# A change to a kernel

A Trainium2 kernel in raw Bass. Each change is traced through the code before it is run; then its result is given, and at the end why.

## The inputs

The reference program's inputs, by name, type and shape:

~~~text
L0_attn_x: float32 [4, 512, 512]
L0_attn_Wq: float32 [512, 2048]
L0_attn_Wk: float32 [512, 2048]
L0_attn_Wv: float32 [512, 2048]
L0_attn_Wproj: float32 [2048, 512]
L0_attn_q_rms_w: float32 [128]
L0_attn_k_rms_w: float32 [128]
L0_attn_subln_w: float32 [128]
L0_ffn_w_router: float32 [512, 8]
L0_ffn_w_fc: float32 [8, 512, 512]
L0_ffn_w_proj: float32 [8, 512, 512]
~~~

## The kernel

This version passes the check below. Parts that the changes do not touch are left out, as marked.

~~~python
from contextlib import ExitStack
import numpy as np
import concourse.bass as bass
from concourse import mybir
dt = mybir.dt
F32, F32R = dt.float32, dt.float32r
ALU = mybir.AluOpType
ACT = mybir.ActivationFunctionType
AX = mybir.AxisListType
P = 128
B, T, C = 4, 512, 512
H, D = 16, 128
EPS = 1e-5
NT = B * T // P
TB = T // P
CT = C // P
HG = 4
# ... lines 18 to 23 stand in the diff
SLOT_TILES = 2 * NT + E - 1
REGION_TILES = NT + 1
SPARE_TILE = E * REGION_TILES
CLEAR_STEPS = NT - 3
CLEARED = SLOT_TILES // CLEAR_STEPS
EARLY_PADS = 3
WB = 24
RAW = 8
W_ROUNDS = NHG * CT
def proj_block(s):
    return (s % 3) * CT + s // 3 if s < 3 * CT else s
def expert_block(e):
    return (CT + FT) * ((e + 2) % 3)
def one(ap):
    return ap.rearrange("p o c -> p (o c)")
def rows_of(ap):
    return ap.rearrange("o p c -> (o p) c")
def attention_phase(nc, sem, x_t, w_all, qk_w, consts, y_scratch, ident, w_raw, w_hi, w_lo, early_loaded, subln_d, subln, yn):
    ident_d, dist_d, slopes_d = consts
    y_of_tile = y_scratch[1:1 + NHG * NT, :, :].rearrange("(g t) p c -> t p g c", g=NHG)
    ctx = ExitStack()
# ... lines 45 to 52 stand in the diff
        x_raw = sb("x_raw", [P, 2, CT * P])
        x_hi = sb("x_hi", [P, 2, CT * P], F32R)
        x_lo = sb("x_lo", [P, 2, CT * P], F32R)
        kt_hi = sb("kt_hi", [P, 2, HG, T], F32R)
        kt_lo = sb("kt_lo", [P, 2, HG, T], F32R)
# ... lines 58 to 72 stand in the diff
        least = small[:, 36:40]
        row_sum = small[:, 40:48]
        def ps(name):
            return ctx.enter_context(nc.psum_tensor(name, [P, GW], F32))
        k_ps, q_ps, v_ps = ps("k_ps"), ps("q_ps"), ps("v_ps")
        kt_ps, qt_ps = ps("kt_ps"), ps("qt_ps")
        score_ps, prob_ps, y_ps = ps("score_ps"), ps("prob_ps"), ps("y_ps")
        const_loaded = sem("const_loaded")
        x_loaded = [sem("x_loaded0"), sem("x_loaded1")]
        w_loaded, w_first = sem("w_loaded"), [sem(f"w_first{m}") for m in range(3)]
        k_first = [sem(f"k_first{c}") for c in range(CT)]
        w_rounded, w_ready = sem("w_rounded"), sem("w_ready")
        x_rounded, x_ready = sem("x_rounded"), sem("x_ready")
        k_projected, q_projected, v_projected = sem("k_projected"), sem("q_projected"), sem("v_projected")
        k_squared, q_squared, y_squared = sem("k_squared"), sem("q_squared"), sem("y_squared")
        k_summed, q_summed, y_summed = sem("k_summed"), sem("q_summed"), sem("y_summed")
        k_rstd, q_rstd, y_rstd = sem("k_rstd"), sem("q_rstd"), sem("y_rstd")
        k_normed, q_normed, y_normed = sem("k_normed"), sem("q_normed"), sem("y_normed")
        k_turned, q_turned = sem("k_turned"), sem("q_turned")
        k_rounded, q_rounded = sem("k_rounded"), sem("q_rounded")
        k_ready, q_ready, v_ready = sem("k_ready"), sem("q_ready"), sem("v_ready")
# ... lines 94 to 99 stand in the diff
        its = NHG * B
        def w_block(group_parity, m, c):
            return group_parity * 3 * CT + m * CT + c
        def raw_block(it, m):
            return ((it + 1) % 2) * CT + m
        FIRST = ((1, 0), (0, CT), (2, 0))
        last_it = its - 1
        @block.sync
        def _(sp):
            for b in range(2):
                sp.nop(nofuse=True).then_inc(y_stored[b], 16)
            first = w_all[0:CT, :, :].rearrange("c p (m j) -> m p c j", m=3)
# ... lines 112 to 120 left out
            sp.dma_start(dist[:, :], dist_d).then_inc(const_loaded, 16)
            sp.dma_start(slopes[:, :], slopes_d).then_inc(const_loaded, 16)
# ... lines 123 to 129 left out
            def body(it, last):
                sp.wait_ge(w_ready, it * 3 + 3 * (CT - 1) + 1)
                sp.dma_start(w_raw[:, bass.ds(raw_block(it, 0), 3), :].rearrange("p m j -> p (m j)"),
                             rows_of(w_all[bass.ds(it + CT, 1), :, :])).then_inc(w_loaded, 16)
                for i in range(TB):
                    if last and i == 1:
                        sp.wait_ge(w_ready, last_it * 3 + 3 * CT)
                        sp.wait_ge(y_stored[1], 16 * (((NHG - 1) * NT + 1) // 2 + 2))
                        sp.dma_start(w_raw[:, CT:2 * CT, :], y_of_tile[0]).then_inc(early_loaded, 16)
                    if not last:
                        sp.wait_ge(x_ready, it * TB + i + 3)
                        sp.dma_start(x_raw[:, i % 2, :], rows_of(x_t[bass.ds((it * TB + i + 4) % NT, 1), :, :]))\
                            .then_inc(x_loaded[i % 2], 16)
                    sp.wait_ge(y_normed, it * TB + i + 1)
                    sp.dma_start(rows_of(y_scratch[bass.ds(it * TB + i, 1), :, :]),
                                 yn[:, i % 2, :]).then_inc(y_stored[i % 2], 16)
            with sp.Fori(0, last_it) as it:
                body(it, False)
            body(last_it, True)
            sp.wait_ge(y_normed, its * TB + 1)
            sp.dma_start(y_scratch[its * TB, :, :], yn[:, 0, :]).then_inc(y_stored[0], 16)
        @block.scalar
        def _(act):
            def square(out, src, projected, count, done):
                if projected is not None:
                    act.wait_ge(projected, count)
                nc.scalar.activation(out[:, :, 0:D], src[:, :].rearrange("p (h d) -> p h d", h=HG), ACT.Square,
                                     scale=float(D) ** -0.5).then_inc(done, 1)
            def round_x(parity, loaded):
                act.wait_ge(x_loaded[parity], loaded)
                nc.scalar.activation(x_hi[:, parity, :], x_raw[:, parity, :], ACT.Copy).then_inc(x_rounded, 1)
            def round_k(parity, i, count):
                act.wait_ge(k_turned, count)
# ... lines 163 to 171 stand in the diff
                nc.scalar.activation(one(vs[:, bass.ds(parity, 1), i, :]), v_ps[:, :], ACT.Copy)\
                    .then_inc(v_ready, 1)
            def round_first(m, at):
                for c in range(CT):
                    if m == 1:
                        act.wait_ge(k_first[c], 16)
                    else:
                        act.wait_ge(w_first[m], 16)
                    nc.scalar.activation(w_hi[:, w_block(0, m, c), :], w_raw[:, at + c, :], ACT.Copy)\
                        .then_inc(w_rounded, 1)
            act.wait_ge(set_up, 1)
            for sq in (ksq, qsq):
                nc.scalar.activation(sq[:, :, D], half[:, :], ACT.Copy, scale=-2 * EPS).then_inc(set_up, 1)
            round_x(0, 16)
            round_first(*FIRST[0])
            round_first(*FIRST[1])
            square(ksq, k_ps, k_projected, 1, k_squared)
            round_x(1, 16)
            square(qsq, q_ps, q_projected, 1, q_squared)
# ... lines 191 to 197 stand in the diff
            square(ysq, y_ps, None, 0, y_squared)
            def body(it, last):
                for i in range(TB):
                    n = it * TB + i
                    width = P * (i + 1)
                    nxt, nxt_i = (it % 2, i + 1) if i < TB - 1 else ((it + 1) % 2, 0)
                    ahead = not (last and i == TB - 1)
                    def softmax(h):
                        act.wait_ge(logits_ready, n * HG + h + 1)
                        nc.scalar.activation(prob[:, 0:width], logit[:, 0:width], ACT.Exp, scale=-1.0,
                                             bias=least[:, h:h + 1],
                                             accum_out=row_sum[:, (i % 2) * HG + h:(i % 2) * HG + h + 1])\
                            .then_inc(probs_ready, 1)
                    def keep_prob_t(h):
                        act.wait_ge(probs_turned, n * HG + h + 1)
                        nc.scalar.activation(prob_t[:, 0:width], prob_ps[:, 0:width], ACT.Copy)\
# ... lines 214 to 218 left out
                    if not (last and i >= 2):
                        round_x(i % 2, it * 32 + 16 * (i // 2 + 2))
                    softmax(1)
                    if ahead:
                        square(qsq, q_ps, q_projected, n + 2, q_squared)
                    keep_prob_t(1)
                    if i < 3:
                        act.wait_ge(w_loaded, it * 16 + 16)
                        nc.scalar.activation(
                            one(w_hi[:, bass.ds(w_block((it // CT + 1) % 2, i, it % CT), 1), :]),
                            one(w_raw[:, bass.ds(raw_block(it, i), 1), :]), ACT.Copy).then_inc(w_rounded, 1)
                    softmax(2)
                    if ahead:
                        round_k(nxt, nxt_i, n + 2)
# ... lines 233 to 239 stand in the diff
                    now_half = slice((i % 2) * HG, (i % 2 + 1) * HG)
                    act.wait_ge(probs_ready, n * HG + HG)
                    nc.scalar.activation(ysq[:, :, D], row_sum[:, now_half], ACT.Square, scale=EPS ** 0.5)
                    square(ysq, y_ps, y_done, n + 1, y_squared)
            with act.Fori(0, last_it) as it:
                body(it, False)
            body(last_it, True)
        @block.gpsimd
        def _(pool):
            def rstd(ms, r, summed, ready, count):
                pool.wait_ge(summed, count)
                nc.gpsimd.tensor_tensor(r, ms, half[:, :], ALU.pow).then_inc(ready, 1)
            def rstd_y(count):
                rstd(y_ms, y_r, y_summed, y_rstd, count)
            def rstd_kq(count):
                rstd(k_ms, k_r, k_summed, k_rstd, count)
                rstd(q_ms, q_r, q_summed, q_rstd, count)
            def body(it, last):
                for i in range(TB):
                    rstd_y(it * TB + i + 1)
                    if not (last and i == TB - 1):
                        rstd_kq(it * TB + i + 2)
            pool.wait_ge(set_up, 5)
            rstd_kq(1)
            with pool.Fori(0, last_it) as it:
                body(it, False)
            body(last_it, True)
            rstd_y(its * TB + 1)
        @block.vector
        def _(dve):
            def heads(ap):
                return ap.rearrange("p (h d) -> p h d", h=HG)
            def row_means(sq, ms, squared, count, done):
                dve.wait_ge(squared, count)
                nc.vector.tensor_reduce(ms, sq[:, :, :], AX.X, ALU.add).then_inc(done, 1)
            def normalise(out, src, r, ready, count, done):
                dve.wait_ge(ready, count)
                nc.vector.tensor_tensor(heads(out), heads(src[:, :]),
                                        r.unsqueeze(2).to_broadcast([P, HG, D]), ALU.mult).then_inc(done, 1)
            def split_x(parity, count):
# ... lines 280 to 290 stand in the diff
                          for t in (kt_hi, kt_lo))
                nc.vector.tensor_tensor(lo, kt_ps[:, :].rearrange("p (h t) -> p h t", h=HG), hi, ALU.subtract)\
                    .then_inc(k_ready, 1)
            nc.vector.memset(half[:, :], -0.5).then_inc(set_up, 1)
            nc.vector.memset(y_ps[:, :], 0.0).then_inc(set_up, 1)
            nc.vector.memset(row_sum, 1.0).then_inc(set_up, 1)
            def split_first(s, m, at):
                for c in range(CT):
                    dve.wait_ge(w_rounded, s * CT + c + 1)
                    blk = w_block(0, m, c)
                    nc.vector.tensor_tensor(w_lo[:, blk, :], w_raw[:, at + c, :], w_hi[:, blk, :],
                                            ALU.subtract).then_inc(w_ready, 1)
            split_x(0, 1)
            split_first(0, *FIRST[0])
            split_first(1, *FIRST[1])
            dve.wait_ge(const_loaded, 64)
            nc.vector.tensor_tensor(q_scale[:, :], qkw[:, 0:1], qkw[:, 1:2], ALU.mult).then_inc(scale_set, 1)
            dve.wait_ge(scale_set, 1)
            nc.vector.tensor_scalar(q_scale[:, :], q_scale[:, :], -float(D) ** -0.5, None, ALU.mult)\
                .then_inc(scale_set, 1)
            row_means(ksq, k_ms, k_squared, 1, k_summed)
            split_x(1, 2)
            row_means(qsq, q_ms, q_squared, 1, q_summed)
# ... lines 314 to 327 stand in the diff
                for i in range(TB):
                    n = it * TB + i
                    width = P * (i + 1)
                    nxt, nxt_i = (it % 2, i + 1) if i < TB - 1 else ((it + 1) % 2, 0)
                    ahead = not (last and i == TB - 1)
                    def logits(h):
                        dve.wait_ge(scored, n * HG + h + 1)
                        dve.nop(nofuse=True)
                        nc.vector.tensor_tensor_reduce(
                            out=logit[:, 0:width], in0=score_ps[:, 0:width],
                            in1=bias[:, h, T - width:T], scale=1.0, scalar=3e38,
                            op0=ALU.add, op1=ALU.min, accum_out=least[:, h:h + 1]).then_inc(logits_ready, 1)
                    logits(0)
                    row_means(ysq, y_ms, y_squared, n + 1, y_summed)
                    dve.wait_ge(y_stored[i % 2], it * 32 + 16 * (i // 2 + 1))
                    normalise(yn[:, i % 2, :], y_ps, y_r, y_rstd, n + 1, y_normed)
                    if ahead:
                        row_means(ksq, k_ms, k_squared, n + 2, k_summed)
                    logits(1)
                    if ahead:
                        normalise(kn[:, :], k_ps, k_r, k_rstd, n + 2, k_normed)
                    if not (last and i >= 2):
                        split_x(i % 2, n + 3)
                    if ahead:
                        row_means(qsq, q_ms, q_squared, n + 2, q_summed)
                    logits(2)
                    if ahead:
# ... lines 355 to 373 stand in the diff
            row_means(ysq, y_ms, y_squared, its * TB + 1, y_summed)
            dve.wait_ge(y_stored[0], 16 * (its * TB // 2 + 1))
            normalise(yn[:, 0, :], y_ps, y_r, y_rstd, its * TB + 1, y_normed)
        @block.tensor
        def _(pe):
            def project(out, m, x_buf, parity, first=0, last=3 * CT):
                for s in range(first, last):
                    c, part = divmod(s, 3)
                    xs = (x_hi, x_hi, x_lo)[part][:, x_buf, c * P:(c + 1) * P]
                    ws = one((w_hi, w_lo, w_hi)[part][:, bass.ds(w_block(parity, m, c), 1), :])
                    mm = nc.tensor.matmul(out[:, :], xs, ws, start=(s == 0), stop=(s == 3 * CT - 1))
                return mm
            def turn(out, src, done):
                for h in range(HG):
                    mm = nc.tensor.transpose(out[:, h * P:(h + 1) * P], src[:, h * D:(h + 1) * D], ident[:, :])
                mm.then_inc(done, 1)
            pe.wait_ge(set_up, 5)
            pe.wait_ge(x_ready, 1)
            for s, ((m, _), out, done) in enumerate(zip(FIRST, (k_ps, q_ps, v_ps),
                                                          (k_projected, q_projected, v_projected))):
                if s == 2:
                    pe.wait_ge(const_loaded, 64)
# ... lines 396 to 402 stand in the diff
                mm.then_inc(done, 1)
            def body(it, last):
                for i in range(TB):
                    n = it * TB + i
                    now = it % 2
                    xb = (i + 1) % 2
                    wp = (it // B) % 2 if i < TB - 1 else ((it + 1) // B) % 2
# ... lines 410 to 422 stand in the diff
                        for j in range(i + 1):
                            mm = nc.tensor.transpose(prob_ps[:, j * P:(j + 1) * P], prob[:, j * P:(j + 1) * P],
                                                     ident[:, :])
                        mm.then_inc(probs_turned, 1)
                    def attend(h):
                        pe.wait_ge(prob_t_ready, n * HG + h + 1)
                        for j in range(i + 1):
                            mm = nc.tensor.matmul(
                                y_ps[:, h * D:(h + 1) * D], prob_t[:, j * P:(j + 1) * P],
                                one(vs[:, bass.ds(now, 1), j, h * D:(h + 1) * D]),
# ... lines 433 to 438 stand in the diff
                        pe.wait_ge(x_ready, n + 2)
                        if i == TB - 1:
                            pe.wait_ge(w_ready, it * 3 + (CT + 1) * 3)
                        project(k_ps, 1, xb, wp).then_inc(k_projected, 1)
                    turn_probs(0)
                    score(1)
                    if ahead:
                        project(q_ps, 0, xb, wp).then_inc(q_projected, 1)
                    pe.wait_ge(v_ready, n + 1)
                    pe.wait_ge(y_normed, n + 1)
                    attend(0)
                    turn_probs(1)
                    score(2)
                    if ahead:
                        pe.wait_ge(k_normed, n + 2)
                        turn(kt_ps, kn, k_turned)
                        project(v_ps, 2, xb, wp, 0, 4)
                    attend(1)
                    turn_probs(2)
                    score(3)
# ... lines 459 to 465 stand in the diff
                        project(v_ps, 2, xb, wp, 8, 12).then_inc(v_projected, 1)
                    attend(3).then_inc(y_done, 1)
            with pe.Fori(0, last_it) as it:
                body(it, False)
            body(last_it, True)
    def wait_for_y(engine):
        engine.wait_ge(y_stored[0], 16 * (its * TB // 2 + 2))
        engine.wait_ge(y_stored[1], 16 * (its * TB // 2 + 1))
    return wait_for_y
def token_steps(engine, step):
    for s in (0, 1):
# ... lines 477 to 486 left out
def residual_phase(nc, sem, y_scratch, w_last, subln, early_loaded, wait_for_y, x_d, w_router, route_consts, w_experts,
# ... lines 488 to 491 left out
    with ctx:
        def sb(name, shape, dtype=F32):
            return ctx.enter_context(nc.sbuf_tensor(name, shape, dtype))
        w_r = sb("w_r", [P, CT, E])
        before = sb("before", [P, P])
        experts = sb("experts", [P, E])
        run = sb("run", [P, E])
        y_raw = sb("y_raw", [P, 2, NHG, GW])
        yt_hi = sb("yt_hi", [P, NHG, GW], F32R)
        yt_lo = sb("yt_lo", [P, NHG, GW], F32R)
# ... lines 502 to 527 left out
        both = sb("both", [P, E], dt.bfloat16)
# ... lines 529 to 533 left out
        turn_ps = [ps(f"turn_ps{g}") for g in range(NHG)]
# ... lines 535 to 554 left out
        y_tiles = y_scratch[1:1 + NHG * NT, :, :].rearrange("(g t) p c -> t p g c", g=NHG)
# ... lines 556 to 558 left out
        LAST = NHG - 1
        def tile_of(tiles, t):
            return tiles[t] if isinstance(t, int) else rows_of(tiles[bass.ds(t, 1), :, :])
        @block.sync
        def _(sp):
            def load_y(t, b):
                src = y_tiles[t] if isinstance(t, int) else \
                    y_tiles[bass.ds(t, 1), :, :, :].rearrange("o p g c -> (o p) g c")
# ... lines 567 to 577 left out
            def step(s, b, h):
                if not before_step(s, 1) and not (isinstance(s, int) and s >= NT - 2):
                    sp.wait_ge(y_turned, s * NHG + NHG)
# ... lines 581 to 583 left out
                if not before_step(s, 1) and not (isinstance(s, int) and s == NT - 1):
                    sp.wait_ge(summed, s)
                    sp.nop(nofuse=True)
                    load_x(s + 1, 1 - b)
                if s_between(s, 1, CLEAR_STEPS):
                    dst = y_slots[:, (s - 1) * CLEARED:s * CLEARED, :] if isinstance(s, int) else \
                        y_slots[:, bass.ds((s - 1) * CLEARED, CLEARED), :]
                    sp.dma_start(dst, zeros[:, :].unsqueeze(1).to_broadcast([P, CLEARED, C])).then_inc(y_cleared, 16)
# ... lines 592 to 598 left out
        def _(act):
            def round_y(g, count):
                act.wait_ge(y_turned, count)
                nc.scalar.activation(yt_hi[:, g, :], turn_ps[g][:, :], ACT.Copy, scale=subln[:, 0:1])\
                    .then_inc(yt_rounded, 1)
            def keep_x1(t, b):
                act.wait_ge(x1_turned, t + 1)
                nc.scalar.activation(x1_t[:, :], x1_ps[:, :], ACT.Copy).then_inc(x1_t_ready, 1)
                out = x1[:, t, :] if isinstance(t, int) else one(x1[:, bass.ds(t, 1), :])
                nc.scalar.activation(out, x1_now[:, b, :], ACT.Copy).then_inc(x1_kept, 1)
            act.wait_ge(early_loaded, 32)
            for g in range(NHG):
# ... lines 611 to 615 left out
            def step(s, b, h):
                for g in range(NHG):
                    if not (isinstance(s, int) and s == NT - 1):
                        round_y(g, s * NHG + NHG + g + 1)
# ... lines 620 to 624 left out
        def _(pool):
            def load_expert(m):
                part = slice(expert_block(0) + m * CT, expert_block(0) + (m + 1) * CT)
                src = w_experts[0, :, m * CT * F:(m + 1) * CT * F].rearrange("p (c f) -> p c f", c=CT)
                pool.dma_start(w_hi[:, part, :], src).then_inc(we_loaded[m], 16)
# ... lines 630 to 636 left out
            pool.wait_ge(y_turned, NHG)
# ... lines 638 to 645 left out
            def dispatch(t, b):
                pool.wait_ge(slots_ready, t + 1)
                pool.nop(nofuse=True)
                for j in range(2):
                    pool.indirect_dma_start(slots_x, bass.IndirectOffsetOnAxis(ap=slot_now[:, b, j:j + 1], axis=0),
# ... lines 651 to 669 left out
        def _(dve):
            def split_y(g, count):
                dve.wait_ge(yt_rounded, count)
                nc.vector.scalar_tensor_tensor(yt_lo[:, g, :], turn_ps[g][:, :], subln[:, 0:1],
                                               yt_hi[:, g, :], ALU.mult, ALU.subtract).then_inc(yt_ready, 1)
            def add_residual(t, b, loaded):
# ... lines 676 to 681 left out
                dve.nop(nofuse=True)
                nc.vector.bn_aggr(mean_var[:, :], stats[:, :]).then_inc(var_ready, 1)
            def layernorm(t, b, sent):
# ... lines 685 to 690 left out
                nc.vector.tensor_scalar(x1_now[:, b, :], res[:, :], mean_var[:, 0:1], rstd[:, 0:1],
                                        ALU.subtract, ALU.mult).then_inc(x1_ready, 1)
            def choose(t):
# ... lines 694 to 696 left out
                dve.nop(nofuse=True)
                nc.vector.max(best[:, :], logits[:, :]).then_inc(best_found, 1)
                dve.wait_ge(best_found, t + 1)
                dve.nop(nofuse=True)
                nc.vector.max_index(best_at[:, :], best[:, :], logits[:, :]).then_inc(best_placed, 1)
                out = gap[:, t:t + 1] if isinstance(t, int) else gap[:, bass.ds(t, 1)]
# ... lines 703 to 706 left out
                nc.vector.tensor_tensor(taken[:, :, :], experts[:, :].unsqueeze(1).to_broadcast([P, 2, E]),
                                        choice[:, :].unsqueeze(2).to_broadcast([P, 2, E]), ALU.is_equal)\
# ... lines 709 to 711 left out
            def place(t, b):
# ... lines 713 to 717 left out
                nc.vector.tensor_tensor(pick[:, :, :], taken[:, :, :],
                                        next_slot[:, :].unsqueeze(1).to_broadcast([P, 2, E]), ALU.mult)\
# ... lines 720 to 724 left out
                out = slot[:, t, :] if isinstance(t, int) else one(slot[:, bass.ds(t, 1), :])
                nc.vector.tensor_copy(out, slot_f[:, :])
            def slot_tables():
# ... lines 728 to 734 left out
                then(nc.vector.tensor_tensor(over[:, :, :], run[:, :].unsqueeze(2).to_broadcast([P, E, NT]),
                                             floors[:, :].rearrange("p (e t) -> p e t", e=E), ALU.is_gt))
                then(nc.vector.tensor_reduce(n_tiles[:, :], over[:, :, :], AX.X, ALU.add))
                then(nc.vector.tensor_tensor_scan(end_tile[:, :], ones[:, 0:E], n_tiles[:, :], 0.0,
                                                  ALU.mult, ALU.add))
                tile_numbers = tiles[:, :].rearrange("p (k e) -> p k e", e=E)
                then(nc.vector.tensor_tensor(past[:, :, :], tile_numbers,
                                             end_tile[:, :].unsqueeze(1).to_broadcast([P, SLOT_TILES, E]), ALU.is_ge))
                then(nc.vector.tensor_tensor(past_n[:, :, :], past[:, :, :],
                                             n_tiles[:, :].unsqueeze(1).to_broadcast([P, SLOT_TILES, E]), ALU.mult))
# ... lines 745 to 747 left out
                then(nc.vector.scalar_tensor_tensor(place_f[:, :], owner_f[:, :], float(REGION_TILES), start_f[:, :],
                                                    ALU.mult, ALU.add))
# ... lines 750 to 759 left out
            for g in range(NHG):
# ... lines 761 to 767 left out
            dve.nop(nofuse=True).then_inc(run_ready, 1)
            nc.vector.tensor_copy(before_b[:, :], before[:, :]).then_inc(set_up, 1)
            def step(s, b, h):
# ... lines 771 to 775 left out
                if turning:
                    split_y(0, s * NHG + NHG + 1)
                if not before_step(s, 1):
                    layernorm(s - 1, 1 - b, None if before_step(s, 3) else 32 * h - 32 + 32 * b)
                if turning:
                    split_y(1, s * NHG + NHG + 2)
                    split_y(2, s * NHG + NHG + 3)
                if not before_step(s, 1):
                    choose(s - 1)
                if turning:
                    split_y(3, s * NHG + NHG + 4)
# ... lines 787 to 794 left out
        def _(pe):
            def turn_y(src, g):
                for h in range(HG):
                    mm = nc.tensor.transpose(turn_ps[g][:, h * P:(h + 1) * P],
                                             src[:, h * P:(h + 1) * P], ident[:, :])
                mm.then_inc(y_turned, 1)
            def project(b, g):
                for h in range(HG):
                    for part in range(3):
                        ys = (yt_hi, yt_hi, yt_lo)[part][:, g, h * P:(h + 1) * P]
                        ws = (w_hi, w_lo, w_hi)[part][:, proj_block(g * HG + h), :]
                        mm = nc.tensor.matmul(out_ps[b][:, :], ys, ws, start=(g == h == part == 0),
                                              stop=(g == NHG - 1 and h == HG - 1 and part == 2))
                return mm
            def turn_x1(t, b):
                pe.wait_ge(x1_ready, t + 1)
                for c in range(CT):
                    mm = nc.tensor.transpose(x1_ps[:, c * P:(c + 1) * P], x1_now[:, b, c * P:(c + 1) * P], ident[:, :])
                mm.then_inc(x1_turned, 1)
            def route(t):
                pe.wait_ge(x1_t_ready, t + 1)
                for c in range(CT):
                    mm = nc.tensor.matmul(router_ps[:, 0:E], x1_t[:, c * P:(c + 1) * P], w_r[:, c, :],
                                          start=(c == 0), stop=(c == CT - 1))
                mm.then_inc(routed, 1)
# ... lines 820 to 824 left out
            for g in range(NHG):
                turn_y(w_raw[:, CT + g, :], g)
            def step(s, b, h):
                for g in range(NHG):
                    pe.wait_ge(yt_ready, s * NHG + g + 1)
                    if before_step(s, 1) and g == LAST:
                        pe.wait_ge(wp_ready, HG)
                    mm = project(b, g)
                    if g == NHG - 1:
                        mm.then_inc(projected, 1)
# ... lines 835 to 852 left out
def expert_phase(nc, sem, w_experts, slots_x, slots_y, y_cleared, out_d, tables, shared):
# ... lines 854 to 856 left out
    with ctx:
        def sb(name, shape, dtype=F32):
            return ctx.enter_context(nc.sbuf_tensor(name, shape, dtype))
# ... lines 860 to 867 left out
        part = sb("part", [P, 2, 2, NT])
# ... lines 869 to 877 left out
        RB = 6
# ... lines 879 to 923 left out
        def _(sp):
            for b in range(2):
                sp.nop(nofuse=True).then_inc(yo_stored[b], 16)
            def load(k, b):
                at = sp.value_load(from_tile[0:1, k:k + 1] if isinstance(k, int) else from_tile[0:1, bass.ds(k, 1)],
                                   min_val=0, max_val=SPARE_TILE)
                return lambda: sp.dma_start(xs[:, b, :], rows_of(x_slots[bass.ds(at, 1), :, :]))\
# ... lines 931 to 946 left out
            def slot_step(k, b, h):
                if more(k, 4):
                    start = load(k + 4, b)
                if more(k, 4):
                    sp.wait_ge(xs_turned, k + 3)
                    sp.nop(nofuse=True)
                    start()
                sp.wait_ge(yo_ready, k + 1)
                sp.nop(nofuse=True)
                out = y_slots[k] if isinstance(k, int) else rows_of(y_slots[bass.ds(k, 1), :, :])
# ... lines 957 to 965 left out
        def _(pool):
            def load_and_split(e, end):
                blk = expert_block(e)
                src = w_experts[e] if isinstance(e, int) else rows_of(w_experts[bass.ds(e, 1), :, :])
# ... lines 970 to 972 left out
                if end is not None:
                    pool.wait_ge(down_done, end)
                    pool.nop(nofuse=True)
                hi = w_hi[:, blk:blk + WT, :] if isinstance(e, int) else w_hi[:, bass.ds(blk, WT), :]
                pool.dma_start(hi.rearrange("p s f -> p (s f)"), src).then_inc(we_loaded, 16)
                pool.wait_ge(we_loaded, 16 * e)
                for s in range(WT):
                    hi, lo = (w[:, blk + s, :] if isinstance(e, int) else one(w[:, bass.ds(blk + s, 1), :])
# ... lines 981 to 988 left out
            with pool.Fori(3, E) as e:
                end = pool.value_load(end_i[0:1, bass.ds(e - 3, 1)], min_val=1, max_val=SLOT_TILES)
# ... lines 991 to 995 left out
            pool.nop(nofuse=True)
            for t in range(NT):
                pool.indirect_dma_start(first_rows(t), None, slots_y,
                                        bass.IndirectOffsetOnAxis(ap=slot_y[:, 0, t:t + 1], axis=0))\
# ... lines 1000 to 1002 left out
            def gather(t):
                if t >= GB:
                    pool.wait_ge(summed, t - GB + 1)
                pool.indirect_dma_start(w_raw[:, t % GB, :], None, slots_y,
                                        bass.IndirectOffsetOnAxis(ap=slot_y[:, 1, t:t + 1], axis=0))\
# ... lines 1008 to 1011 left out
            for t in range(NT):
                if t + GB - 1 < NT:
                    gather(t + GB - 1)
                if t % 2 == 1 and t < NT - 2 or t >= NT - 2:
                    n = 2 if t < NT - 2 else 1
                    part = slice((t + 1 - n) % RB, (t + 1 - n) % RB + n)
                    pool.wait_ge(var_biased, t + 1)
                    nc.gpsimd.tensor_tensor(rstd[:, part], var_eps[:, part], half[:, 0:n], ALU.pow)\
                        .then_inc(rstd_ready, n)
        @block.scalar
        def _(act):
            act.nop(nofuse=True).then_inc(hid_ready, 1)
            nc.scalar.activation(gate[:, 1, :], gap[:, :], ACT.Exp).then_inc(gap_exp, 1)
            def round_x(b, count):
                act.wait_ge(xs_turned, count)
# ... lines 1027 to 1045 left out
            for t in range(NT):
# ... lines 1047 to 1050 left out
                nc.scalar.activation(fin[:, b, :], res[:, q, :], ACT.Identity, scale=rstd[:, q:q + 1],
                                     bias=minus_mean[:, q:q + 1]).then_inc(fin_ready, 1)
        @block.vector
        def _(dve):
# ... lines 1055 to 1061 left out
            then(nc.vector.tensor_tensor(beyond[:, :, :], all_slots.unsqueeze(2).to_broadcast([P, 2 * NT, E - 1]),
                                         bases[:, 1:E].unsqueeze(1)
                                         .to_broadcast([P, 2 * NT, E - 1]), ALU.is_gt))
            then(nc.vector.tensor_scalar(shrink[:, :], n_tiles[:, 0:E - 1], -float(REGION_TILES), float(P),
                                         ALU.add, ALU.mult))
            then(nc.vector.tensor_tensor(beyond[:, :, :], beyond[:, :, :],
                                         shrink[:, :].unsqueeze(1).to_broadcast([P, 2 * NT, E - 1]), ALU.mult))
# ... lines 1069 to 1079 left out
            then(nc.vector.tensor_tensor(gate[:, 1, :], gate[:, 1, :], gate[:, 0, :], ALU.mult))
            for j in range(2):
                nc.vector.tensor_tensor(part[:, j, 0, :], gate[:, 0, :], lower[:, j, :], ALU.mult)
                op = nc.vector.tensor_tensor(part[:, j, 1, :], gate[:, 1, :], lower[:, 1 - j, :], ALU.mult)
            then(op)
            nc.vector.tensor_tensor(gate[:, :, :], part[:, :, 0, :], part[:, :, 1, :], ALU.add).then_inc(gates_known, 1)
            def split_x(b, count):
                dve.wait_ge(xt_rounded, count)
                nc.vector.tensor_tensor(xt_lo[:, b, :], xt_ps[b][:, :], xt_hi[:, b, :], ALU.subtract)\
                    .then_inc(xt_ready, 1)
            def square(b, count):
                dve.wait_ge(relu_done, count)
                nc.vector.tensor_tensor(hid[:, b, :], relu[:, :], relu[:, :], ALU.mult).then_inc(hid_ready, 1)
# ... lines 1093 to 1105 left out
            def scale_mean(t):
                q = t % RB
                dve.wait_ge(rstd_ready, t + 1)
                nc.vector.scalar_tensor_tensor(minus_mean[:, q:q + 1], mean_var[:, q, 0:1], -1.0, rstd[:, q:q + 1],
                                               ALU.mult, ALU.mult).then_inc(mean_ready, 1)
            dve.wait_ge(first_gathered, 16 * NT)
            for t in range(NT):
                nc.vector.scalar_tensor_tensor(x1[:, t, :], first_rows(t), gate[:, 0, t:t + 1],
                                               x1[:, t, :], ALU.mult, ALU.add).then_inc(first_added, 1)
            def add_second(t):
# ... lines 1116 to 1119 left out
                nc.vector.scalar_tensor_tensor(res[:, t % RB, :], w_raw[:, t % GB, :], gate[:, 1, t:t + 1],
                                               x1[:, t, :], ALU.mult, ALU.add).then_inc(summed, 1)
# ... lines 1122 to 1139 left out
        def _(pe):
            def turn_x(b, loaded):
                pe.wait_ge(xs_loaded[b], loaded)
                for c in range(CT):
                    mm = nc.tensor.transpose(xt_ps[b][:, c * P:(c + 1) * P], xs[:, b, c * P:(c + 1) * P], ident[:, :])
                mm.then_inc(xs_turned, 1)
            def times(out, b, hi, lo, first_block):
                for c in range(CT):
                    for part in range(3):
                        a = (hi, hi, lo)[part][:, b, c * P:(c + 1) * P]
                        w = one((w_hi, w_lo, w_hi)[part][:, bass.ds(first_block + c, 1), :])
                        mm = nc.tensor.matmul(out[:, :], a, w, start=(c == part == 0), stop=(c == CT - 1 and part == 2))
                return mm
            def load_owner(k):
                at = owner[0:1, k:k + 1] if isinstance(k, int) else owner[0:1, bass.ds(k, 1)]
                return pe.value_load(at, min_val=0, max_val=E - 1)
            def up(b, e, count):
                pe.wait_ge(xt_ready, count)
# ... lines 1158 to 1163 left out
            def slot_step(k, b, h):
                pe.wait_ge(hid_ready, k + 2)
                for c in range(FT):
                    mm = nc.tensor.transpose(ht_ps[b][:, c * P:(c + 1) * P], hid[:, b, c * P:(c + 1) * P], ident[:, :])
                mm.then_inc(hid_turned, 1)
# ... lines 1169 to 1176 left out
def build(nc, a, out_d):
    y_scratch = nc.dram_tensor("y_scratch", [NHG * NT + 1, P, GW], F32).ap()
# ... lines 1179 to 1181 left out
    with ctx:
        def sem(name):
            return ctx.enter_context(nc.semaphore(name))
        def sb(name, shape, dtype=F32):
            return ctx.enter_context(nc.sbuf_tensor(name, shape, dtype))
        w_raw = sb("w_raw", [P, RAW, GW])
        w_hi = sb("w_hi", [P, WB, GW], F32R)
        w_lo = sb("w_lo", [P, WB, GW], F32R)
# ... lines 1190 to 1193 left out
        wait_for_y = attention_phase(nc, sem, a["x_t"], a["w_all"], a["qk_w"], (a["ident"], a["dist"], a["slopes"]),
# ... lines 1195 to 1200 left out
        def pad(engine, e):
            at = engine.value_load(run_i[0:1, e:e + 1], min_val=0, max_val=(SPARE_TILE - 1) * P)
            engine.dma_start(slots_x[bass.ds(at, P), :], zeros[:, :]).then_inc(padded[min(e, EARLY_PADS)], 16)
# ... lines 1204 to 1208 left out
                  sem("tables_known"), padded, pad)
        shared = (ident, w_raw, w_hi, w_lo,
                  sb("x1", [P, NT, C]),
                  sb("gap", [P, NT]),
                  sb("slot", [P, NT, 2]),
                  sem("we_split"), sem("raw_loaded"), [sem("dispatched0"), sem("dispatched1")])
        residual_phase(nc, sem, y_scratch, a["w_last"], subln, early_loaded, wait_for_y, a["x"], a["w_router"],
                       (a["before"], a["experts"], a["bases"], a["floors"], a["tiles"]), a["w_experts"],
                       x1_now, slot_now, run_i, zeros, slots_x, slots_y, y_cleared, tables, shared)
        expert_phase(nc, sem, a["w_experts"], slots_x, slots_y, y_cleared, out_d, tables, shared)
def layout(inputs):
    x = np.ascontiguousarray(inputs["L0_attn_x"]).reshape(B * T, C)
# ... lines 1221 to 1227 stand in the diff
    proj = np.asarray(inputs["L0_attn_Wproj"]).reshape(NHG * HG, P, C)
    w_all = np.concatenate([qkv.transpose(3, 1, 2, 0, 4).reshape(W_ROUNDS, P, 3 * GW),
                            proj[:3 * CT].reshape(CT, 3, P, C).transpose(0, 2, 1, 3).reshape(CT, P, 3 * C)])
    experts = np.concatenate([np.asarray(inputs["L0_ffn_w_fc"]).reshape(E, CT, P, F),
                              np.asarray(inputs["L0_ffn_w_proj"]).reshape(E, FT, P, C)], axis=1)
    bases = np.arange(E) * REGION_TILES * P
    floors = bases[:, None] + np.concatenate([[-1], P * np.arange(1, NT)])[None, :]
    return {
        "x_t": np.ascontiguousarray(x.reshape(NT, P, CT, P).transpose(0, 3, 2, 1)).reshape(NT, P, CT * P),
        "x": x,
        "w_all": np.ascontiguousarray(w_all),
        "w_last": np.ascontiguousarray(proj[3 * CT:].transpose(1, 0, 2)),
        "w_experts": np.ascontiguousarray(experts.transpose(0, 2, 1, 3)).reshape(E, P, (CT + FT) * F),
        "qk_w": np.ascontiguousarray(np.stack([inputs["L0_attn_q_rms_w"], inputs["L0_attn_k_rms_w"]], axis=1)),
        "subln_w": np.ascontiguousarray(inputs["L0_attn_subln_w"]).reshape(D, 1),
        "w_router": np.ascontiguousarray(inputs["L0_ffn_w_router"]),
        "ident": np.eye(P, dtype=np.float32), "dist": dist, "slopes": rows(slopes),
        "before": np.triu(np.ones((P, P), np.float32), 1),
        "experts": rows(np.arange(E)), "bases": rows(bases), "floors": rows(floors),
        "tiles": rows(np.repeat(np.arange(SLOT_TILES), E)),
    }
def kernel(**inputs):
# ... lines 1250 to 1254 left out
    out_d = nc.dram_tensor("out", [B * T, C], F32, kind="ExternalOutput").ap()
    build(nc, aps, out_d)
    result = run_bass_kernel_spmd(nc, [{f"in_{n}": v for n, v in arrays.items()}], core_ids=[0])
    return result.results[0]["out"].reshape(B, T, C)
~~~

## The check

Each version is built for the chip and then run in the instruction-level simulator with its race detector on. The run must end, and the outputs must be finite and agree with the reference within bounds. A version can fail by a data race, a semaphore race, a deadlock, NaN or inf, wrong values, a read of memory that it has not written, or a refusal by the build. The simulator fills memory that was never written with NaN and refuses most reads of bytes that still belong to an earlier tile.

## Change 1, to the kernel above

~~~diff
--- before.py
+++ after.py
@@ -18,6 +18,7 @@
 NHG = H // HG
 GW = HG * D
 MASKED = 1e30
+GROUP_SLOPE = 2.0 ** (-HG / 2)
 E = 8
 F = 512
 FT = F // P
@@ -45,8 +46,7 @@
     with ctx:
         def sb(name, shape, dtype=F32):
             return ctx.enter_context(nc.sbuf_tensor(name, shape, dtype))
-        dist = sb("dist", [P, T])
-        slopes = sb("slopes", [P, H])
+        slopes = sb("slopes", [P, HG])
         qkw = sb("qkw", [P, 2])
         q_scale = sb("q_scale", [P, 1])
         half = sb("half", [P, HG])
@@ -58,15 +58,18 @@
         vs = sb("vs", [P, 2, TB, GW])
         qt_hi = sb("qt_hi", [P, HG, P], F32R)
         qt_lo = sb("qt_lo", [P, HG, P], F32R)
+        kt_first = sb("kt_first", [P, HG, P])
         ksq = sb("ksq", [P, HG, D + 1])
         qsq = sb("qsq", [P, HG, D + 1])
         ysq = sb("ysq", [P, HG, D + 1])
         kn = sb("kn", [P, GW])
-        qn = sb("qn", [P, GW])
+        q_store = sb("q_store", [P, GW + P])
+        qn, qt_first = q_store[:, 0:GW], q_store[:, P:P + GW].rearrange("p (h t) -> p h t", h=HG)
         bias = sb("bias", [P, HG, T])
         logit = sb("logit", [P, T])
         prob = sb("prob", [P, T])
         prob_t = sb("prob_t", [P, T])
+        dist = prob_t
         small = sb("small", [P, 64])
         k_ms, q_ms, y_ms = small[:, 0:4], small[:, 4:8], small[:, 8:12]
         k_r, q_r, y_r = small[:, 24:28], small[:, 28:32], small[:, 32:36]
@@ -94,6 +97,7 @@
         scored, logits_ready, probs_ready = sem("scored"), sem("logits_ready"), sem("probs_ready")
         probs_turned, prob_t_ready = sem("probs_turned"), sem("prob_t_ready")
         y_done = sem("y_done")
+        k_first_kept = sem("k_first_kept")
         y_stored = [sem("y_stored0"), sem("y_stored1")]
         set_up, scale_set, biases_set = sem("set_up"), sem("scale_set"), sem("biases_set")
         block = ctx.enter_context(nc.Block())
@@ -163,9 +167,10 @@
                 nc.scalar.activation(
                     kt_hi[:, bass.ds(parity, 1), :, i * P:(i + 1) * P].rearrange("p a h t -> p (a h) t"),
                     kt_ps[:, :].rearrange("p (h t) -> p h t", h=HG), ACT.Copy).then_inc(k_rounded, 1)
-            def round_q(count):
+            def round_q(i, count):
                 act.wait_ge(q_turned, count)
-                nc.scalar.activation(qt_hi[:, :, :], qt_ps[:, :].rearrange("p (h t) -> p h t", h=HG),
+                out = qt_first if i == 0 else qt_hi[:, :, :]
+                nc.scalar.activation(out, qt_ps[:, :].rearrange("p (h t) -> p h t", h=HG),
                                      ACT.Copy, scale=q_scale[:, 0:1]).then_inc(q_rounded, 1)
             def keep_v(parity, i, count):
                 act.wait_ge(v_projected, count)
@@ -191,7 +196,7 @@
             round_first(*FIRST[2])
             round_k(0, 0, 1)
             act.wait_ge(scale_set, 2)
-            round_q(1)
+            round_q(0, 1)
             keep_v(0, 0, 1)
             act.wait_ge(set_up, 5)
             nc.scalar.activation(ysq[:, :, D], row_sum[:, 4:8], ACT.Square, scale=EPS ** 0.5)
@@ -233,7 +238,7 @@
                     keep_prob_t(2)
                     softmax(3)
                     if ahead:
-                        round_q(n + 2)
+                        round_q(nxt_i, n + 2)
                     keep_prob_t(3)
                     if ahead:
                         keep_v(nxt, nxt_i, n + 2)
@@ -280,11 +285,17 @@
                 dve.wait_ge(x_rounded, count)
                 nc.vector.tensor_tensor(x_lo[:, parity, :], x_raw[:, parity, :], x_hi[:, parity, :],
                                         ALU.subtract).then_inc(x_ready, 1)
-            def split_q(count):
+            def split_q(i, count):
                 dve.wait_ge(q_rounded, count)
+                if i == 0:
+                    dve.nop(nofuse=True).then_inc(q_ready, 1)
+                    return
                 nc.vector.scalar_tensor_tensor(qt_lo[:, :, :].rearrange("p h t -> p (h t)"), qt_ps[:, :], q_scale[:, 0:1],
                                                qt_hi[:, :, :].rearrange("p h t -> p (h t)"), ALU.mult, ALU.subtract)\
                     .then_inc(q_ready, 1)
+            def keep_first_k(count):
+                dve.wait_ge(k_turned, count)
+                nc.vector.tensor_copy(kt_first[:, :, :].rearrange("p h t -> p (h t)"), kt_ps[:, :]).then_inc(k_first_kept, 1)
             def split_k(parity, i, count):
                 dve.wait_ge(k_rounded, count)
                 hi, lo = (t[:, bass.ds(parity, 1), :, i * P:(i + 1) * P].rearrange("p a h t -> p (a h) t")
@@ -314,14 +325,22 @@
             normalise(kn[:, :], k_ps, k_r, k_rstd, 1, k_normed)
             normalise(qn[:, :], q_ps, q_r, q_rstd, 1, q_normed)
             split_first(2, *FIRST[2])
+            keep_first_k(1)
             split_k(0, 0, 1)
             dve.wait_ge(scale_set, 2)
-            split_q(1)
-            def set_biases(hg):
+            split_q(0, 1)
+            def set_biases():
                 for h in range(HG):
-                    nc.vector.tensor_scalar(bias[:, h, :], dist[:, :], slopes[:, bass.ds(hg * HG + h, 1)], None,
-                                            ALU.mult).then_inc(biases_set, 1)
-                dve.wait_ge(biases_set, hg * HG + HG)
+                    nc.vector.tensor_scalar(bias[:, h, :], dist[:, :], slopes[:, h:h + 1], None, ALU.mult)\
+                        .then_inc(biases_set, 1)
+                dve.wait_ge(biases_set, HG)
+                dve.nop(nofuse=True)
+            def next_biases(hg):
+                dve.wait_ge(logits_ready, (hg + 1) * B * TB * HG)
+                for h in range(HG):
+                    nc.vector.tensor_scalar(bias[:, h, :], bias[:, h, :], GROUP_SLOPE, None, ALU.mult)\
+                        .then_inc(biases_set, 1)
+                dve.wait_ge(biases_set, hg * HG + 2 * HG)
                 dve.nop(nofuse=True)
             def body(hg, b, last):
                 it = hg * B + b
@@ -355,19 +374,21 @@
                         normalise(qn[:, :], q_ps, q_r, q_rstd, n + 2, q_normed)
                     logits(3)
                     if ahead:
+                        if nxt_i == 0:
+                            keep_first_k(n + 2)
                         split_k(nxt, nxt_i, n + 2)
-                        split_q(n + 2)
+                        split_q(nxt_i, n + 2)
                     if i < 3:
                         dve.wait_ge(w_rounded, it * 3 + 3 * CT + i + 1)
                         blk = w_block((hg + 1) % 2, i, b)
                         nc.vector.tensor_tensor(
                             one(w_lo[:, bass.ds(blk, 1), :]), one(w_raw[:, bass.ds(raw_block(it, i), 1), :]),
                             one(w_hi[:, bass.ds(blk, 1), :]), ALU.subtract).then_inc(w_ready, 1)
+            set_biases()
             with dve.Fori(0, NHG - 1) as hg:
-                set_biases(hg)
                 with dve.Fori(0, B) as b:
                     body(hg, b, False)
-            set_biases(NHG - 1)
+                next_biases(hg)
             with dve.Fori(0, B - 1) as b:
                 body(NHG - 1, b, False)
             body(NHG - 1, B - 1, True)
@@ -396,7 +417,7 @@
                     pe.wait_ge(k_normed, 1)
                     turn(kt_ps, kn, k_turned)
                     pe.wait_ge(q_normed, 1)
-                    turn(qt_ps, qn, q_turned)
+                    turn(qt_ps, qn[:, :], q_turned)
                 for c in range(CT):
                     pe.wait_ge(w_ready, s * CT + c + 1)
                     mm = project(out, m, 0, 0, 3 * c, 3 * c + 3)
@@ -410,13 +431,14 @@
                     width = P * (i + 1)
                     ahead = not (last and i == TB - 1)
                     def score(h):
+                        if i == 0:
+                            nc.tensor.matmul(score_ps[:, 0:width], qt_first[:, h, :], kt_first[:, h, :],
+                                             start=True, stop=True).then_inc(scored, 1)
+                            return
                         for part in range(3):
                             qs = (qt_hi, qt_hi, qt_lo)[part][:, h, :]
-                            ks = (kt_hi, kt_lo, kt_hi)[part]
-                            keys = ks[:, bass.ds(now, 1), h, 0:width]
-                            keys = keys.to_broadcast([P, 2, P]) if i == 0 else one(keys)
-                            mm = nc.tensor.matmul(score_ps[:, 0:max(width, 2 * P)], qs, keys,
-                                                  start=(part == 0), stop=(part == 2))
+                            keys = one((kt_hi, kt_lo, kt_hi)[part][:, bass.ds(now, 1), h, 0:width])
+                            mm = nc.tensor.matmul(score_ps[:, 0:width], qs, keys, start=(part == 0), stop=(part == 2))
                         mm.then_inc(scored, 1)
                     def turn_probs(h):
                         pe.wait_ge(probs_ready, n * HG + h + 1)
@@ -433,6 +455,8 @@
                                 start=(j == 0), stop=(j == i))
                         return mm
                     pe.wait_ge(k_ready, n + 1)
+                    if i == 0:
+                        pe.wait_ge(k_first_kept, it + 1)
                     pe.wait_ge(q_ready, n + 1)
                     score(0)
                     if ahead:
@@ -459,7 +483,7 @@
                     if ahead:
                         project(v_ps, 2, xb, wp, 4, 8)
                         pe.wait_ge(q_normed, n + 2)
-                        turn(qt_ps, qn, q_turned)
+                        turn(qt_ps, qn[:, :], q_turned)
                     attend(2)
                     turn_probs(3)
                     if ahead:
@@ -1221,7 +1245,7 @@
     row, col = np.arange(P)[:, None], np.arange(T)[None, :]
     dist = (T - P + row - col).astype(np.float32)
     dist[dist < 0] = MASKED
-    slopes = np.array([2.0 ** (-(i + 1) / 2) for i in range(H)], np.float32)
+    slopes = np.array([2.0 ** (-(i + 1) / 2) for i in range(HG)], np.float32)
     def rows(v):
         return np.ascontiguousarray(np.broadcast_to(np.asarray(v, np.float32).reshape(1, -1), (P, np.size(v))))
     qkv = np.stack([np.asarray(inputs["L0_attn_W" + m]).reshape(CT, P, NHG, GW) for m in "qkv"])
~~~

### Trace

1. Hunks in order.
 - `GROUP_SLOPE` = 2^(-4/2) = 0.25.
 - `dist` loses its buffer and becomes `prob_t`. `slopes` shrinks to [P, 4].
 - New `kt_first` [P, 4, 128]. `qn` and `qt_first` share `q_store` [P, 640].
 - New semaphore `k_first_kept`.
 - `round_q(i, count)` writes `qt_first` at i == 0 and `qt_hi` otherwise. The setup and loop calls follow.
 - `split_q(i, count)` becomes a nop with an increment at i == 0. `keep_first_k` copies `kt_ps`.
 - `set_biases` runs once, and `next_biases` scales `bias` in place.
 - `turn` takes `qn[:, :]`. `score` at i == 0 is one F32 matmul. PE gains a wait on `k_first_kept`. Host slopes become 4 wide.

2. Does the space still fit? In bytes per partition:
 - `w_raw` 16384, `w_hi` and `w_lo` 98304, three x buffers 12288, `kt_hi`/`kt_lo` 32768, `vs` 16384, `qt_hi`/`qt_lo` 4096: 180224.
 - `kt_first` 2048, three squares 6192, `kn` 2048, `q_store` 2560, `bias` 8192, `logit`/`prob`/`prob_t` 6144, `small` 256: 207664.
 - Four small tensors add 44. `yn` at 4096, `ident` at 512 and `subln` at 4, if allocated before the phase, give 212320.
 The Trainium skill, under SBUF, gives about 208 KiB usable, or 212992. Growth is 2048 + 512 - 2048 - 48 = 464. The outer allocation lines are left out, but the printed parts fit with a few hundred bytes left before any padding.

3. Who writes `dist` before it is read, and who overwrites it? `sp.dma_start(dist[:, :], dist_d)` fills `prob_t`. DVE passes `dve.wait_ge(const_loaded, 64)` in setup, before `set_biases()`. The first overwrite is ACT's `keep_prob_t(0)` at n = 0, which waits `probs_turned` 1, hence `probs_ready` 1, hence `logits_ready` 1. DVE issues `logits(0)` only after `dve.wait_ge(biases_set, HG)` with all four reads complete. The DMA finished before that too. The alias closes there.

4. Are the biases right? Slopes are 2^(-(i+1)/2), so head h+4 has 0.25 times head h, exact in fp32. For hg = 0, `next_biases` waits `logits_ready` 1·4·4·4 = 64, all of group 0, then four in-place scalings raise `biases_set` from 4 to 8 = 0·4 + 8. For hg = 2 the waits are 192 and 16. The masked entries start at 1e30 times a slope and keep at least 1/64 of that, still dominating. In-place source and output coincide fully, so the overlap hazard of partially shifted operands does not arise. The last group runs with three scalings, as needed.

5. `q_store` overlap: `qn` is columns 0:512, and `qt_first` is 128:640, head h at 128+128h.
 - Setup: DVE normalises `qn`, PE turns all four heads, and `q_turned` 1 releases ACT's `round_q(0, 1)`. All reads of `qn` are over before it is overwritten.
 - Step n = 0, i = 0: DVE's normalise for count 2 follows `logits(2)`, which waited `scored` 3. Scores 0, 1, 2 read 128:256, 256:384, 384:512 and are complete. Score 3 reads 512:640, outside `qn`. No clash, even if score 3 is still running.
 - Step i = 3, n = 3: `round_q(0, 5)` waits `q_turned` 5. The earlier readers of 512:640 were at n = 0, passed by `logits(3)` and later chains through PE. The next write of `qn`, count 6, follows `logits(2)` of n = 4.
 The overlap is exactly the one the schedule allows.

6. Does the nop publish `q_ready` too soon? `dve.wait_ge(q_rounded, count)` precedes it, and `q_rounded` is attached to ACT's activation. The PSUM page of the Trainium skill warns that a trailing nop does not signal completion of the same engine's prior work. Here the data come from ACT, whose completion was waited, and K has its own semaphores. PE's next `turn(qt_ps, ...)` follows that `q_ready`, so ACT's read of `qt_ps` is over. The count still rises once per step, so the n+1 waits hold.

7. `kt_first` and its counts. `keep_first_k(1)` gives 1, and PE at it = 0 waits 1. At it = 0, i = 3 the call gives 2, and it = 1 waits 2. The last iteration, it = 15, waits 16, made at it = 14; `ahead` suppresses the one after. Write after read: scores of i = 0 finished before DVE passed `logits(3)` of that step, well before i = 3. `kt_ps` is next written after PE waits both `k_ready` and `k_first_kept`. No deadlock appears: `k_turned` for n+2 is issued by PE before `attend(1)`, without needing the copy.

8. Do ACT and DVE touch the `kt_ps` bank unordered? `round_k` waits `k_turned`, and `keep_first_k` waits the same `k_turned`, not `k_rounded`. Both only read. The PSUM page says two engines on one bank and quadrant collide on hardware, reads against reads included. In the loop at i = 3, `round_k` follows `softmax(2)`. DVE arrives only after PE has turned four blocks, run three score matmuls, and `logits(3)` has run over 512 columns. In setup DVE first does the `qn` normalise and four weight subtractions after `k_normed`. The reads are likely to lie apart in time, but no wait orders them. Bytes cannot be spoiled by two reads in an access-order sense. Whether the detector objects to a read-read pair by order alone is not settled here, so this stays open.

9. Operands and values of the i == 0 score. `qt_first` and `kt_first` are both F32, stationary [128, 128], moving 128 columns, output columns 0:128 of one bank. `logits` reads only `0:width` = 0:128. `start=True, stop=True` with one product is complete, and exact operands replace the split ones. PE, ACT and DVE all access legal memories. For i ≥ 1 widths are 256 to 512, and `kt_hi`/`kt_lo` still receive block 0 through `round_k` and `split_k`, so nothing unwritten is read. `qt_hi` and `qt_lo` are first written for i = 1 before their first use.

10. Weighing. Space, counts, aliases and values close. The riskiest new overlap is `qn` against `qt_first`, closed by `dve.wait_ge(scored, n * HG + h + 1)` at h = 2 plus head 3 lying beyond column 512. The remaining doubt is the unordered pair of reads of `kt_ps`, a possible bank conflict rather than a certain one on every schedule. The forecast leans to a pass, with that conflict as the main alternative.

Verdict before the run: it passes the check (chance of passing: 66 in 100).

### Result

The version failed with a data race.

~~~text
PsumBankConflict: PSUM bank conflict (core 0): DVE READ(kt_ps) and the earlier Activation READ(kt_ps) both use PSUM bank 3, partitions 0-31, and nothing orders them: the earlier instruction is Activation instruction #19 and engine DVE is only synchronized with Activation instructions through #18.
Prior Instruction I-228 : ACT Activation wait:S[k_turned]>=1 out=[dt.float32r@kt_hi_set:[[4096, 128], [512, 4], [1, 128]]] in=[dt.float32@kt_ps_set:[[512, 128], [1, 512]], 0, 1, 0] func=ActivationFunctionType.Copy  update:S[k_rounded]++1
Current Instruction I-794 : DVE TensorCopy wait:S[k_turned]>=1 out=[dt.float32@kt_first_set:[[512, 128], [1, 512]]] in=[dt.float32@kt_ps_set:[[512, 128], [1, 512]]]  update:S[k_first_kept]++1
~~~

## Trying a fix

Step 8 found this. Activation #19 is `round_k` (I-228) and I-794 is `keep_first_k`, both released by `k_turned` 1. DVE is synchronized only through #18, so the reads of bank 3 are unordered. The copy has to wait for `k_rounded`.

~~~diff
--- before.py
+++ after.py
@@ -295,5 +295,5 @@
                     .then_inc(q_ready, 1)
             def keep_first_k(count):
-                dve.wait_ge(k_turned, count)
+                dve.wait_ge(k_rounded, count)
                 nc.vector.tensor_copy(kt_first[:, :, :].rearrange("p h t -> p (h t)"), kt_ps[:, :]).then_inc(k_first_kept, 1)
             def split_k(parity, i, count):
~~~

ACT's `round_k` raises `k_rounded` when its read of `kt_ps` ends, so setup and loop copies both follow it. `split_k` already waited for the same count immediately after the copy, so no new cycle arises. PE's next turn still follows `k_ready` and `k_first_kept`. Space and counts do not change. A fault hidden so far in the `q_store` or `prob_t` overlap is the main remaining risk, though their waits recount correctly. Chance of passing: 88 in 100.

The patched version passed the check.

The run confirms that this order clears the reported conflict and shows no second fault; the patched version was not run on a chip. The patch cures the fault: ACT's read of `kt_ps` must end before DVE's copy begins, in setup and in the loop calls alike. It keeps the whole change. No other printed place needs the same repair.

## Why change 1 failed

The rule is in the PSUM page and in the message: two engines may not be in one bank and quadrant at once, reads against reads included. Before the change, DVE first read `kt_ps` in `split_k`, behind `dve.wait_ge(k_rounded, count)`; the new copy ran ahead of that wait.

On a chip, overlapping reads raise `PSUM_COLLISION` and mostly return wrong data.

The trace in hindsight. Step 8 found the pair and the missing order and quoted the read-against-read rule, then argued that "Bytes cannot be spoiled by two reads in an access-order sense" and left the place open. The PSUM page it cited says that colliding readers mostly get wrong data, so the rule was already settled.

Its judgement that the reads are "likely to lie apart in time" was also unfounded. In setup the `qn` normalise and the four weight subtractions do not ensure a distance, because `split_first(2, ...)` waits for ACT's last `round_first(2)` copy. Only the final subtraction follows that, while ACT's next instruction is `round_k`. In the loop, `logits(3)` orders DVE only after `softmax(2)`, and `round_k` comes after it on ACT. Step 10 then weighed the conflict by schedule, while the message goes by order: "nothing orders them".

Step 2 adds correctly to 212320 for the parts it lists and says that outer allocation lines are left out. Where `x1_now`, `zeros` and others handed over in `build` are allocated is not printed, so step 10 could not count space as closed; the build accepted both the failing and the patched version. The counts in steps 3 to 7 hold.

To carry over. When a change adds a second engine's access to a PSUM bank and quadrant, read or write, look for a wait or a chain of waits that lets one access complete before the other starts, in either order. A shared wait on the producer alone leaves two readers unordered.
